# A change to a kernel

A Trainium2 kernel in raw Bass. Each change is traced through the code before it is run; then its result is given, and at the end why.

## The inputs

The reference program's inputs, by name, type and shape:

~~~text
L0_attn_a_x: float32 [4, 1024, 256]
L0_attn_a_w_qkv: float32 [256, 768]
L0_attn_a_b_qkv: float32 [768]
L0_attn_a_w_out: float32 [256, 256]
L0_attn_a_b_out: float32 [256]
L0_attn_b_log_dt: float32 [256]
L0_attn_b_A_real_log: float32 [256, 64]
L0_attn_b_A_imag: float32 [256, 64]
L0_attn_b_C_real: float32 [256, 64]
L0_attn_b_C_imag: float32 [256, 64]
L0_attn_b_D: float32 [256]
L0_attn_b_W_out: float32 [256, 512]
L0_attn_b_b_out: float32 [512]
L0_ffn_w_gate: float32 [704, 256]
L0_ffn_w_up: float32 [704, 256]
L0_ffn_w_down: float32 [256, 704]
~~~

## The kernel

This version passes the check below. Parts that the changes do not touch are left out, as marked.

~~~python
from contextlib import ExitStack
import numpy as np
import concourse.bass as bass
from concourse import mybir
F32 = mybir.dt.float32
BF16 = mybir.dt.bfloat16
I32 = mybir.dt.int32
ALU = mybir.AluOpType
ACT = mybir.ActivationFunctionType
AX = mybir.AxisListType
P = 128
BATCH, SEQ, D = 4, 1024, 256
DT = D // P
TPB = SEQ // P
NT = BATCH * TPB
HEADS, HD = 16, 16
HALF_WINDOW = 32
QW = 32
KW = QW + 2 * HALF_WINDOW
WPT = P // QW
VC = HD + 1
FIRST_REGION = 48128
FF = 704
FFT = -(-FF // P)
BLOCK = 16
XB, HB = D // BLOCK, FF // BLOCK
WB = HB + XB
WN = FF + D
AHEAD = 4
WSTEPS = NT + AHEAD
WIDE = 512
NARROW = FF - WIDE
MODES = 64
CH = 64
CPT = P // CH
SUB = CH // 2
NCHUNK = SEQ // CH
LA, LB = 32, 32
HC = 16
GN = HC * LB
GCH = D // HC
ROW = SEQ + P
TW = SEQ + CH
G, RING = 2, 6
CPB = 8
EPS = 1e-5
NEG = -1e30
TWO22 = float(2 ** 22)
CLAMP = 1.5 * TWO22
TIE = 1.0 - 2.0 ** -22
MAGIC = 1.5 * 2 ** 23
TWO_PI = 6.283184
B_QKV, B_OUT, B_S4 = 0, 3 * D, 4 * D
LEAD = 6
UNITS = 4 * NT
HALVES = NT // 4
class Signals(dict):
    def __init__(self, nc, ctx):
        super().__init__()
        self.nc, self.ctx = nc, ctx
    def __missing__(self, name):
        self[name] = self.ctx.enter_context(self.nc.semaphore(name))
        return self[name]
class Count:
    def __init__(self):
        self.value = 0
    def up(self):
        self.value += 1
        return self.value
def hybrid_block_kernel(nc, a, out):
    pe, act, dve, pool, sp = nc.tensor, nc.scalar, nc.vector, nc.gpsimd, nc.sync
    with ExitStack() as ctx:
        s = Signals(nc, ctx)
        def sb(name, shape, dt, where=ctx):
            return where.enter_context(nc.sbuf_tensor(name, shape, dt))
        def dram(name, shape, dt):
            return nc.dram_tensor(name, shape, dt, kind="Internal").ap()
        banks = ctx.enter_context(nc.psum_tensor("banks", [P, 8, 512], F32))
# ... lines 79 to 94 left out
        mv = sb("mv", [P, 6, 2], F32)
        rstd = sb("rstd", [P, 6, 1], F32)
        nbias = sb("nbias", [P, 6, 1], F32)
        kern_rev = dram("kern_rev", [D, 2, ROW], BF16)
        qk_rows = dram("qk_rows", [2, 2, 2, HEADS, HD, SEQ // 2], BF16)
# ... lines 100 to 129 left out
        def ffn_buffers(tag, own):
            return dict(val=[sb(f"{tag}_val{i}", [P, WN], F32, own) for i in range(3)],
                        sc=[sb(f"{tag}_sc{i}", [P, 3, WB], F32, own) for i in range(3)],
                        wT=[sb(f"{tag}_wT{i}", [P, 2, 8, P], BF16, own) for i in range(3)])
        with ExitStack() as own:
            ffn1 = ffn_buffers("f1", own)
            sp_xn = [sb(f"sp_xn{i}", [P, D], F32, own) for i in range(2)]
            sp_xh = [sb(f"sp_xh{i}", [P, 2, D], BF16, own) for i in range(2)]
        with ExitStack() as own:
            y = sb("s4_y", [P, NT, D], F32, own)
# ... lines 140 to 142 left out
        PR, PT = 5, 3
        with ExitStack() as own:
# ... lines 145 to 147 left out
            Q = sb("q_stack", [P, HEADS // 2, SEQ], BF16, own)
            K = sb("k_stack", [P, 2, HEADS // 2, SEQ + 2 * HALF_WINDOW], BF16, own)
# ... lines 150 to 157 left out
        with ExitStack() as own:
            X = sb("s4_x", [P, BATCH * NCHUNK, 2, D], BF16, own)
            T = [sb(f"s4_t{i}", [P, G, TW + SUB], BF16, own) for i in range(RING)]
# ... lines 161 to 163 left out
        B_T, B_AV, B_O, B_X, B_QK, B_G = 2, 3, 4, 5, 6, 7
        B_GATE, B_UP, B_GU, B_H0, B_H1, B_D, B_MAG, B_Z = 0, 1, 2, 3, 4, 5, 6, 3
        mag = banks[:, B_MAG:B_MAG + 2, :].rearrange("p b n -> p (b n)")
        def step_of(c):
            f, k = divmod(c, WSTEPS)
            return f, k, slice(0 if k >= AHEAD else FF, WN if k < NT else FF)
        def x_step(m):
            return m // NT * WSTEPS + m % NT
        def matmul3(o, lhs, rhs, start, stop):
            pe.matmul(o, lhs[0], rhs[0], start=start, stop=False)
            pe.matmul(o, lhs[0], rhs[1], start=False, stop=False)
            return pe.matmul(o, lhs[1], rhs[0], start=False, stop=stop)
        def by_tile(bank):
            return bank.rearrange("p (c t) -> p c t", c=DT)
        STEPS = range(-LEAD, NT + 2)
        GEN0, WQ0, PERIOD = 24, 24, 8
        def gen_at(slot):
            c, j = divmod(slot - GEN0, PERIOD)
            return (c, j) if 0 <= c < GCH else (None, None)
        WJOBS = [(r, min(P, FF - r * P)) for r in range(FFT)] + [(r, P) for r in range(DT)]
        def wq_at(slot):
            w, j = divmod(slot - WQ0, PERIOD)
            return (w, j) if 0 <= w < len(WJOBS) else (None, None)
        def wq_rounds(w):
            return w if w <= FFT else FFT + 2 * (w - FFT)
        def wq_parts(w, half):
            r, rows = WJOBS[w]
            if w < FFT:
                return [(c * 2 + g, g * D + c * P, P) for c in range(DT) for g in range(2)]
            chunks = range(4) if half == 0 else range(4, FFT)
            return [(c - 4 * half, c * P, min(P, FF - c * P)) for c in chunks]
        def wq_copies(w, half, v):
            r, rows = WJOBS[w]
            bank = banks[:, B_G, :].rearrange("p (q t) -> p q t", t=P)
            if w < FFT:
                return [(wgu[:, v, :, :, r * P:r * P + rows],
                         bank.rearrange("p (c g) t -> p c g t", c=DT)[:, :, :, 0:rows])]
            if half == 0:
                return [(wdn[:, v, 0:4, r * P:(r + 1) * P], bank)]
            return [(wdn[:, v, 4, r * P:(r + 1) * P], bank[:, 0, :]),
                    (wdn[0:FF % P, v, 5, r * P:(r + 1) * P], bank[0:FF % P, 1, :])]
# ... lines 205 to 308 left out
        def wq_loaded(w):
            return 32 * (w + 1) if w < FFT else 32 * FFT + 16 * (w + 1 - FFT)
        def pool_program():
            step = Count()
            def settle(ins):
                ins.then_inc(s["pool_step"], 1)
                pool.wait_ge(s["pool_step"], step.up())
            pool.memset(zeros[:], 0.0).then_inc(s["zeros"], 1)
            for t in (ident, flip, identb, minus_one, wmask):
                settle(pool.memset(t[:], 0.0))
            settle(pool.memset(ones3[:], 1.0))
            settle(pool.memset(mhalf[:], -0.5))
            for t, base, stride in ((ident, 0, -1), (identb, 0, -1), (flip, 1 - P, 1)):
                settle(pool.affine_select(out=t[:], in_=t[:], compare_op=ALU.not_equal, fill=1.0, base=base,
                                          pattern=[[stride, P]], channel_multiplier=1))
            settle(pool.affine_select(out=minus_one[:], in_=minus_one[:], compare_op=ALU.not_equal, fill=-1.0, base=0,
                                      pattern=[[-1, P]], channel_multiplier=1))
            for v in range(3):
                for g in range(WPT):
                    rows = wmask[QW * g:QW * (g + 1), v, :]
                    settle(pool.affine_select(out=rows, in_=rows, compare_op=ALU.is_ge, fill=NEG, base=0,
                                              pattern=[[1, KW]], channel_multiplier=-1))
                    settle(pool.affine_select(out=rows, in_=rows, compare_op=ALU.is_ge, fill=NEG,
                                              base=2 * HALF_WINDOW, pattern=[[-1, KW]], channel_multiplier=1))
            settle(pool.memset(wmask[0:QW, 0, 0:HALF_WINDOW], NEG))
            settle(pool.memset(wmask[P - QW:P, 2, KW - HALF_WINDOW:KW], NEG))
            for b in range(2):
                for e in (0, SEQ + HALF_WINDOW):
                    settle(pool.memset(K[:, b, :, e:e + HALF_WINDOW], 0.0))
            for i in range(2):
                settle(pool.memset(vt[i][:], 1.0))
            settle(pool.memset(wdn[FF % P:P, :, FFT - 1, :], 0.0))
            for t, v in ((half_re[0:64, 0:1], 1.0), (half_re[64:P, 0:1], 0.0), (half_re[0:64, 1:2], 0.0),
                         (half_re[64:P, 1:2], 1.0), (ph[:, 0:1], 0.25), (ph[:, 1:2], 0.25 * TWO_PI),
                         (ph[0:64, 2:3], 0.25), (ph[64:P, 2:3], 0.0), (ph[0:64, 3:4], 0.25 * TWO_PI),
                         (ph[64:P, 3:4], 0.0), (e31[:], 0.0), (drow[:], 0.0), (e31[:, LA - 1:LA], 1.0)):
                settle(pool.memset(t, v))
            settle(pool.iota(cnti[:], pattern=[[-1, LB]], base=LB - 1, channel_multiplier=0))
            pool.memset(stats[:], 0.0).then_inc(s["const"], 1)
            for k in STEPS:
                for u in range(4):
                    slot = 4 * (k + LEAD) + u
                    if u == 0 and k + LEAD < NT:
                        pool_rstd(k + LEAD, (k + LEAD) % 2, "at_aggr", "at_rstd", step)
                    pool_wq(slot)
                    pool_gen(slot)
            for f in range(2):
                for k in range(-AHEAD, NT + 4):
                    c = f * WSTEPS + k + AHEAD
                    if 0 <= k + AHEAD < NT:
                        m = f * NT + k + AHEAD
                        pool_rstd(m, 2 + m % 2, "f_aggr", "f_rstd", step)
                    if f == 0 and 0 <= k - 4 < NT:
                        pool_rstd(k - 4, 4 + k % 2, "sp_aggr", "sp_rstd", step)
                    if -AHEAD <= k - 1 < NT:
                        pool_scale(c - 1)
                        pool_unit(c - 1)
        def pool_rstd(n, slot, aggr, done, step):
            pool.wait_ge(s[aggr], n + 1)
            if done == "f_rstd" and n >= 2:
                pool.wait_ge(s["f_norm"], n - 1)
            if done == "sp_rstd" and n >= 2:
                pool.wait_ge(s["sp_norm"], n - 1)
            pool.tensor_scalar(rstd[:, slot, :], mv[:, slot, 1:2], EPS, None, ALU.add).then_inc(s["pool_step"], 1)
            pool.wait_ge(s["pool_step"], step.up())
            if done == "at_rstd":
                pool.tensor_tensor(rstd[:, slot, :], rstd[:, slot, :], mhalf[:], ALU.pow).then_inc(s[done], 1)
                return
            pool.tensor_tensor(rstd[:, slot, :], rstd[:, slot, :], mhalf[:], ALU.pow).then_inc(s["pool_step"], 1)
            pool.wait_ge(s["pool_step"], step.up())
            pool.tensor_scalar(nbias[:, slot, :], mv[:, slot, 0:1], rstd[:, slot, :], -1.0, ALU.mult, ALU.mult
                               ).then_inc(s[done], 1)
        def pool_wq(slot):
            w, j = wq_at(slot)
            if j == 3:
                r, rows = WJOBS[w]
                n = 2 * D if w < FFT else FF
                nb = n // BLOCK
                mag = wq_mag[0:rows, 0:n].rearrange("p (n k) -> p n k", k=BLOCK)
                pool.wait_ge(s["wq_quant"], w + 1)
                pool.tensor_tensor(mag, mag, wq_sc[0:rows, 0:nb].unsqueeze(2).to_broadcast([rows, nb, BLOCK]), ALU.mult
                                   ).then_inc(s["wq_unit"], 1)
        def pool_gen(slot):
            c, j = gen_at(slot)
            if c is None:
                return
            hs = slice(c * HC, (c + 1) * HC)
            v3 = lambda t: t[:].rearrange("p (h b) -> p h b", b=LB)
            by_h = lambda t: t[:, hs].unsqueeze(2).to_broadcast([P, HC, LB])
            by_b = cnt[:].unsqueeze(1).to_broadcast([P, HC, LB])
            if j == 0:
                if c == 0:
                    pool.wait_ge(s["gen_setup"], 1)
                else:
                    pool.wait_ge(s["kern_mm"], c)
                pool.tensor_tensor(v3(g_a), by_h(f), by_b, ALU.mult).then_inc(s["gen_a"], 1)
                pool.tensor_tensor(v3(g_P), by_h(f32), by_b, ALU.mult).then_inc(s["gen_p"], 1)
                pool.tensor_tensor(v3(g_mag), by_h(dre), by_b, ALU.mult)
                pool.tensor_tensor(v3(g_k), by_h(dre32), by_b, ALU.mult).then_inc(s["gen_mag"], 1)
            if j == 5:
                pool.wait_ge(s["d_in"], 16)
                pool.tensor_copy(drow[:, :, LB - 1:LB], dvec[:, hs].unsqueeze(2)).then_inc(s["gen_d"], 1)
        def pool_scale(c):
            f, k, cols = step_of(c)
            b, i = ffn[f], c % 3
            blocks = slice(cols.start // BLOCK, cols.stop // BLOCK)
            nb = blocks.stop - blocks.start
            val = b["val"][i][:, cols].rearrange("p (n k) -> p n k", k=BLOCK)
            pool.wait_ge(s["f_recip"], c + 1)
            pool.tensor_tensor(val, val, b["sc"][i][:, 2, blocks].unsqueeze(2).to_broadcast([P, nb, BLOCK]), ALU.mult
                               ).then_inc(s["f_scaled"], 1)
            pool.tensor_scalar(b["sc"][i][:, 1, blocks], b["sc"][i][:, 0, blocks], 1.0 / 6.0, 1e-12, ALU.mult, ALU.max
                               ).then_inc(s["f_units"], 1)
        def pool_unit(c):
            f, k, cols = step_of(c)
            b, i = ffn[f], c % 3
            blocks = slice(cols.start // BLOCK, cols.stop // BLOCK)
            nb = blocks.stop - blocks.start
            val = b["val"][i][:, cols].rearrange("p (n k) -> p n k", k=BLOCK)
            pool.wait_ge(s["f_units"], c + 1)
            pool.wait_ge(s["f_quant"], c + 1)
            pool.tensor_tensor(val, val, b["sc"][i][:, 1, blocks].unsqueeze(2).to_broadcast([P, nb, BLOCK]), ALU.mult
                               ).then_inc(s["f_unit"], 1)
        def act_program():
            for k in STEPS:
                for u in range(4):
                    act_slot(k, u, 4 * (k + LEAD) + u)
            for k in range(-AHEAD, NT + 4):
                act_feed(0, k)
                if 0 <= k - 4 < NT:
                    n = k - 4
                    act.wait_ge(s["sp_rstd"], n + 1)
                    if n >= 2:
                        act.wait_ge(s["sp_low"], n - 1)
                        act.wait_ge(s[f"x_spread{n % 2}"], 128 * (n // 2))
                    act.activation(sp_xn[n % 2][:], x[:, n, :], ACT.Identity, bias=nbias[:, 4 + n % 2, :],
                                   scale=rstd[:, 4 + n % 2, :]).then_inc(s["sp_norm"], 1)
                    act.wait_ge(s["sp_norm"], n + 1)
                    act.activation(sp_xh[n % 2][:, 0, :], sp_xn[n % 2][:], ACT.Copy).then_inc(s["sp_high"], 1)
            for b in range(D // CPB):
                for g in range(4 * b, 4 * b + 4):
                    act_double(g + 4)
                if b == 0:
                    continue
                act_gelu(b - 1)
            act_gelu(D // CPB - 1)
            for k in range(-AHEAD - 2, NT + 4):
                act_feed(1, k)
        def act_feed(f, k):
            c = f * WSTEPS + k + AHEAD
            if -AHEAD <= k - 3 < NT:
                act_low(c - 3)
            if 0 <= k + AHEAD < NT:
                act_norm(f * NT + k + AHEAD)
            if 0 <= k < NT:
                act_silu(f * NT + k)
            if f == 1 and 0 <= k + AHEAD + 2 < NT:
                act_y_high(k + AHEAD + 2)
            if f == 1 and 0 <= k + AHEAD + 1 < NT:
                act_gate(k + AHEAD + 1)
            if -AHEAD <= k - 1 < NT:
                act_abs(c - 1)
            if -AHEAD <= k - 2 < NT:
                act_high(c - 2)
        def act_y_high(n):
            act.wait_ge(s["y_turned"], n + 1)
            if n >= 2:
                act.wait_ge(s["z"], n - 1)
            act.activation(yT[n % 2][:, 0], by_tile(banks[:, B_D, D:2 * D]), ACT.Copy).then_inc(s["y_high"], 1)
        def act_gate(n):
            act.wait_ge(s["z"], n + 1)
            if n >= 2:
                act.wait_ge(s["gated"], n - 1)
            act.activation(sg[n % 2][:], banks[:, B_Z, D:2 * D], ACT.Tanh, scale=0.5).then_inc(s["sigmoid"], 1)
        def act_slot(k, u, slot):
            U = 4 * k + u
            p = k + LEAD
            if slot in W_SLOTS:
                i = W_SLOTS.index(slot)
                dst, c = WPIECES[i]
                act.wait_ge(s[f"plain_in{i % 3}"], 16 * (i // 3 + 1))
                act.activation(dst[:, 0, :, c:c + D], plain[i % 3][:], ACT.Copy).then_inc(s["w_high"], 1)
            if 0 <= U - 1 < UNITS:
                act.wait_ge(s["centred"], U)
                act.activation(pr[(U - 1) % PR][:], pr[(U - 1) % PR][:], ACT.Exp, scale=float(HD) ** -0.5
                               ).then_inc(s["exp"], 1)
            if 0 <= U - 2 < UNITS:
                act.wait_ge(s["turned"], U - 1)
                if U - 2 >= PT:
                    act.wait_ge(s["av"], U - 1 - PT)
                act.activation(pT[(U - 2) % PT][:], banks[0:KW, B_T, :].rearrange("p (h t) -> p h t", h=4), ACT.Copy
                               ).then_inc(s["probs_T"], 1)
            if u == 0 and 0 <= k - 2 < NT:
                n = k - 2
                act.wait_ge(s["o_turned"], n + 1)
                if n >= 2:
                    act.wait_ge(s["out_proj"], n - 1)
                act.activation(oT[n % 2][:, 0], by_tile(banks[:, B_O, 0:D]), ACT.Copy).then_inc(s["o_high"], 1)
            if u == 0 and 0 <= p - 1 < NT:
                n = p - 1
                pos = (n % 4) * P
                act.wait_ge(s["qk_proj"], n + 1)
                if n >= 4:
                    act.wait_ge(s["qk_out"], 128 * (n // 4))
                act.activation(qk[:, :, :, 0, pos:pos + P], banks[:, B_QK, :].rearrange("p (w c t) -> p w c t", w=2, c=DT),
                               ACT.Copy).then_inc(s["qk_high"], 1)
                act.wait_ge(s["v_proj"], n + 1)
                act.wait_ge(s["const"], 1)
                if n >= 2:
                    act.wait_ge(s[f"v_row{n % 2}"], 16 * (n // 2))
                act.activation(vt[n % 2][:, :, 0:HD], banks[:, B_X, D:2 * D].rearrange("p (h d) -> p h d", h=HEADS),
                               ACT.Copy).then_inc(s["v_copied"], 1)
            if u == 2 and p < NT:
                act.wait_ge(s["x_turned"], p + 1)
                if p >= 2:
                    act.wait_ge(s["v_proj"], p - 1)
                act.activation(at_xT[p % 2][:, 0], by_tile(banks[:, B_X, 0:D]), ACT.Copy).then_inc(s["x_high"], 1)
            act_wq(slot)
            act_gen(slot)
        def act_wq(slot):
            w, j = wq_at(slot)
            if j == 1:
# ... lines 531 to 533 left out
                if w:
                    act.wait_ge(s["wq_turned"], wq_rounds(w))
                act.activation(wq_mag[0:rows, 0:n], wq_val[0:rows, 0:n], ACT.Abs, scale=TWO22).then_inc(s["wq_abs"], 1)
            if j == 4 or (j == 5 and w >= FFT):
                half = j - 4
# ... lines 539 to 541 left out
                for dst, src in wq_copies(w, half, 0):
                    ins = act.activation(dst, src, ACT.Copy)
                ins.then_inc(s["wq_high"], 1)
        def act_gen(slot):
            c, j = gen_at(slot)
            if slot == GEN_SINES:
                act.wait_ge(s["gen_turns"], 1)
                act.activation(er[:], er[:], ACT.Sin, bias=ph[:, 1:2], scale=-TWO_PI)
                act.activation(ei[:], ei[:], ACT.Sin, scale=-TWO_PI).then_inc(s["gen_sines"], 1)
            if j == 3:
                act.wait_ge(s["gen_mag"], c + 1)
                act.activation(g_mag[:], g_mag[:], ACT.Exp)
                act.activation(g_k[:], g_k[:], ACT.Exp)
                act.wait_ge(s["gen_turns"], c + 2)
                act.activation(g_Q[:], g_Q[:], ACT.Sin, bias=ph[:, 3:4], scale=-TWO_PI)
                act.activation(g_cos[:], g_cos[:], ACT.Sin, bias=ph[:, 1:2], scale=-TWO_PI)
                act.activation(g_sin[:], g_sin[:], ACT.Sin, scale=-TWO_PI).then_inc(s["gen_sines"], 1)
            if j == 6:
                act.wait_ge(s["kern_mm"], c + 1)
                if c >= 2:
                    act.wait_ge(s[f"kern_out{c % 2}"], 32 * (c // 2))
                act.activation(kh[c % 2][:, 0, :], banks[0:LA, B_G, :], ACT.Copy).then_inc(s["kern_high"], 1)
        def act_silu(m):
            c = x_step(m) + AHEAD
            val = ffn[m // NT]["val"][c % 3]
            act.wait_ge(s["f_gate"], m + 1)
            act.wait_ge(s["f_turned"], c - 2)
            act.activation(val[:, WIDE:FF], banks[:, B_GU, 0:NARROW], ACT.Silu).then_inc(s["f_silu_n"], 1)
            act.activation(val[:, 0:WIDE], banks[:, B_GATE, :], ACT.Silu).then_inc(s["f_silu"], 1)
        def act_norm(m):
            c = x_step(m)
            act.wait_ge(s["f_rstd"], m + 1)
            if c >= 3:
                act.wait_ge(s["f_turned"], c - 2)
            if m == 0:
                act.wait_ge(s["kern_low"], GCH)
                for i in range(2):
                    act.wait_ge(s[f"kern_out{i}"], 16 * GCH)
            if m == NT:
                act.wait_ge(s["conv"], D // G)
            act.activation(ffn[m // NT]["val"][c % 3][:, FF:WN], x[:, m % NT, :], ACT.Identity,
                           bias=nbias[:, 2 + m % 2, :], scale=rstd[:, 2 + m % 2, :]).then_inc(s["f_norm"], 1)
        def act_abs(c):
            f, k, cols = step_of(c)
            act.wait_ge(s["f_scaled"], c + 1)
            if c:
                act.wait_ge(s["f_quant"], c)
            act.activation(mag[:, cols], ffn[f]["val"][c % 3][:, cols], ACT.Abs, scale=TWO22).then_inc(s["f_abs"], 1)
        def turned(c):
            f, k, cols = step_of(c)
            return ([(B_H0, 0, 4)] if k >= AHEAD else []) + [(B_H1, 4 if k >= AHEAD else 6, 8 if k < NT else 6)]
        def act_high(c):
            f, k, cols = step_of(c)
            act.wait_ge(s["f_turned"], c + 1)
            if k >= 3:
                act.wait_ge(s["f_up"], f * NT + min(k - 2, NT))
            if k >= AHEAD + 3:
                act.wait_ge(s["f_down"], f * NT + k - AHEAD - 2)
            for bank, c0, c1 in turned(c):
                o = banks[:, bank, (c0 % 4) * P:(c0 % 4 + c1 - c0) * P]
                ins = act.activation(ffn[f]["wT"][c % 3][:, 0, c0:c1].rearrange("p c t -> p (c t)"), o, ACT.Copy)
            ins.then_inc(s["f_high"], 1)
        def act_low(c):
            f, k, cols = step_of(c)
            act.wait_ge(s["f_rest"], c + 1)
            for bank, c0, c1 in turned(c):
                o = banks[:, bank, (c0 % 4) * P:(c0 % 4 + c1 - c0) * P]
                ins = act.activation(ffn[f]["wT"][c % 3][:, 1, c0:c1].rearrange("p c t -> p (c t)"), o, ACT.Copy)
            ins.then_inc(s["f_low"], 1)
        def act_double(g):
            if g < D // G and g % 8 == 7:
                act.wait_ge(s[f"ring{g % RING}"], 32 * (g // RING + 1))
                t = T[g % RING]
                act.activation(t[CH:P, :, 0:TW], t[0:CH, :, SUB:SUB + TW], ACT.Copy).then_inc(s["doubled_act"], 1)
        def act_gelu(b):
            dst = y[:, :, b * CPB:(b + 1) * CPB].rearrange("p n c -> p c n")
            act.wait_ge(s["summed"], b + 1)
            act.activation(dst, dst, ACT.Gelu_apprx_tanh).then_inc(s["gelu"], 1)
        dve_step = Count()
        def dve_program():
            setup = dve_gen_setup()
            for k in STEPS:
                for u in range(4):
                    slot = 4 * (k + LEAD) + u
                    dve_slot(k, u, slot)
                    for _ in range(SETUP_PER_SLOT):
                        next(setup, None)
            for k in range(-AHEAD, NT + 4):
                c = k + AHEAD
                if 0 <= k - 4 < NT:
                    dve_resid(k - 4)
                    dve_stats(k - 4, 4 + k % 2, "sp_aggr", ("f_res", k - 3))
                if k + AHEAD < NT:
                    dve_stats(k + AHEAD, 2 + k % 2, "f_aggr", ("a_res", k + AHEAD + 1))
                if 0 <= k < NT:
                    dve_h(k)
                if -AHEAD <= k - 1 < NT:
                    dve_quant(c - 1)
                if 0 <= k - 4 < NT:
                    n = k - 4
                    dve.wait_ge(s["sp_high"], n + 1)
                    dve.tensor_tensor(sp_xh[n % 2][:, 1, :], sp_xn[n % 2][:], sp_xh[n % 2][:, 0, :], ALU.subtract
                                      ).then_inc(s["sp_low"], 1)
                if k < NT:
                    dve_scales(c)
            for g in range(4):
                dve_double(g)
            for b in range(D // CPB):
                for g in range(4 * b, 4 * b + 4):
                    dve_double(g + 4)
                if b:
                    dve_sum(b - 1)
            dve_sum(D // CPB - 1)
            for k in range(-AHEAD - 2, NT + 4):
                c = WSTEPS + k + AHEAD
                if 0 <= k - 4 < NT:
                    dve_resid(NT + k - 4)
                if 0 <= k + AHEAD < NT:
                    dve_stats(NT + k + AHEAD, 2 + k % 2, "f_aggr", ("gate_res", k + AHEAD + 1))
                n = k + AHEAD + 2
                if 0 <= n < NT:
                    dve.wait_ge(s["y_high"], n + 1)
                    dve.tensor_tensor(yT[n % 2][:, 1], by_tile(banks[:, B_D, D:2 * D]), yT[n % 2][:, 0], ALU.subtract
                                      ).then_inc(s["y_low"], 1)
                n = k + AHEAD + 1
                if 0 <= n < NT:
                    dve.wait_ge(s["sigmoid"], n + 1)
                    dve.scalar_tensor_tensor(out=sg[n % 2][:], in0=sg[n % 2][:], scalar=1.0, in1=banks[:, B_Z, 0:D],
                                             op0=ALU.add, op1=ALU.mult).then_inc(s["gated"], 1)
                    dve.wait_ge(s["gated"], n + 1)
                    dve.scalar_tensor_tensor(out=x[:, n, :], in0=sg[n % 2][:], scalar=0.5, in1=x[:, n, :],
                                             op0=ALU.mult, op1=ALU.add).then_inc(s["gate_res"], 1)
                if 0 <= k < NT:
                    dve_h(NT + k)
                if -AHEAD <= k - 1 < NT:
                    dve_quant(c - 1)
                if -AHEAD <= k < NT:
                    dve_scales(c)
        def dve_stats(n, slot, done, ready):
            if ready:
                dve.wait_ge(s[ready[0]], ready[1])
            dve.bn_stats(stats[:, slot, :], x[:, n % NT, :]).then_inc(s["dve_step"], 1)
            dve.wait_ge(s["dve_step"], dve_step.up())
            if done == "f_aggr" and n >= 2:
                dve.wait_ge(s["f_rstd"], n - 1)
            if done == "sp_aggr" and n >= 2:
                dve.wait_ge(s["sp_rstd"], n - 1)
            dve.bn_aggr(mv[:, slot, :], stats[:, slot, :]).then_inc(s[done], 1)
        def dve_slot(k, u, slot):
            U = 4 * k + u
            p = k + LEAD
            if slot == 1:
                dve_bias_split()
            if slot - 1 in W_SLOTS:
                i = W_SLOTS.index(slot - 1)
                dst, c = WPIECES[i]
                dve.wait_ge(s["w_high"], i + 1)
                dve.tensor_tensor(dst[:, 1, :, c:c + D], plain[i % 3][:], dst[:, 0, :, c:c + D], ALU.subtract
                                  ).then_inc(s["w_low"], 1)
            if u == 3 and 0 <= k - 1 < NT:
                n = k - 1
                o = banks[:, B_AV, 0:HEADS * VC].rearrange("p (h c) -> p h c", h=HEADS)
                dve.wait_ge(s["av"], 4 * (n + 1))
                dve.reciprocal(rs[:, n % 2, :].unsqueeze(2), o[:, :, HD:VC]).then_inc(s["dve_step"], 1)
                dve.wait_ge(s["dve_step"], dve_step.up())
                if n >= 2:
                    dve.wait_ge(s["o_turned"], n - 1)
                dve.tensor_tensor(oh[n % 2][:], o[:, :, 0:HD], rs[:, n % 2, :].unsqueeze(2).to_broadcast([P, HEADS, HD]),
                                  ALU.mult).then_inc(s["heads_out"], 1)
            if 0 <= U < UNITS:
                i = U % PR
                scores = banks[:, U % 2, 0:4 * KW].rearrange("p (h k) -> p h k", h=4)
                dve.wait_ge(s["scores"], U + 1)
                dve.tensor_reduce(mx[:, i, :], scores, AX.X, ALU.max).then_inc(s["dve_step"], 1)
                dve.wait_ge(s["dve_step"], dve_step.up())
                if U >= PR:
                    dve.wait_ge(s["turned"], U + 1 - PR)
                dve.tensor_tensor(pr[i][:], scores, mx[:, i, :].unsqueeze(2).to_broadcast([P, 4, KW]), ALU.subtract
                                  ).then_inc(s["centred"], 1)
            if u == 0 and 0 <= p - 1 < NT:
                pos = ((p - 1) % 4) * P
                dve.wait_ge(s["qk_high"], p)
                dve.tensor_tensor(qk[:, :, :, 1, pos:pos + P], banks[:, B_QK, :].rearrange("p (w c t) -> p w c t", w=2, c=DT),
                                  qk[:, :, :, 0, pos:pos + P], ALU.subtract).then_inc(s["qk_low"], 1)
            if u == 0 and p < NT:
                if p == 0:
                    dve.wait_ge(s["const"], 1)
                dve_stats(p, p % 2, "at_aggr", (f"x_in{p // 4}", 16))
            if u == 1 and 0 <= k - 2 < NT:
                n = k - 2
# ... lines 732 to 734 left out
            if u == 1 and p < NT:
                dve.wait_ge(s["at_rstd"], p + 1)
                if p >= 2:
                    dve.wait_ge(s["x_turned"], p - 1)
                dve.tensor_scalar(at_xn[p % 2][:], x[:, p, :], mv[:, p % 2, 0:1], rstd[:, p % 2, :],
                                  ALU.subtract, ALU.mult).then_inc(s["at_norm"], 1)
            if u == 2 and 0 <= k - 2 < NT:
                n = k - 2
                dve.wait_ge(s["out_proj"], n + 1)
                dve.tensor_tensor(x[:, n, :], banks[:, B_O, D:2 * D], x[:, n, :], ALU.add).then_inc(s["a_res"], 1)
            if u == 2 and p < NT:
                dve.wait_ge(s["x_high"], p + 1)
# ... lines 747 to 750 left out
        def dve_bias_split():
            dve.wait_ge(s["b_in"], 48)
            for k in range(3):
                dve.tensor_copy(bpart[:, k, :], bcol[:]).then_inc(s["dve_step"], 1)
                dve.wait_ge(s["dve_step"], dve_step.up())
                if k < 2:
                    dve.tensor_tensor(bcol[:], bcol[:], bpart[:, k, :], ALU.subtract).then_inc(s["dve_step"], 1)
                    dve.wait_ge(s["dve_step"], dve_step.up())
            dve.memset(mx[:, 0, :], 0.0).then_inc(s["b_split"], 1)
# ... lines 760 to 803 left out
            def near_zero(dst, turns, phase, done):
                dve.tensor_scalar(dst, turns, phase, MAGIC, ALU.add, ALU.add).then_inc(s["dve_step"], 1)
                dve.wait_ge(s["dve_step"], dve_step.up())
                dve.scalar_tensor_tensor(out=dst, in0=dst, scalar=MAGIC, in1=turns, op0=ALU.subtract, op1=ALU.subtract
                                         ).then_inc(s[done], 1)
# ... lines 809 to 829 left out
        def dve_gen_setup():
            def settle(ins):
                ins.then_inc(s["dve_step"], 1)
                dve.wait_ge(s["dve_step"], dve_step.up())
# ... lines 834 to 914 left out
            yield dve.tensor_scalar(be[:], t1, -1.0, None, ALU.mult).then_inc(s["gen_setup"], 1)
        def dve_scales(c):
            f, k, cols = step_of(c)
            b, i = ffn[f], c % 3
            blocks = slice(cols.start // BLOCK, cols.stop // BLOCK)
            most, rec = b["sc"][i][:, 0, blocks], b["sc"][i][:, 2, blocks]
            if k < NT:
                dve.wait_ge(s["f_norm"], f * NT + k + 1)
            if k >= AHEAD:
                dve.wait_ge(s["f_h"], f * NT + k - AHEAD + 1)
            if c >= 3:
                dve.wait_ge(s["f_unit"], c - 2)
            dve.tensor_reduce(most, b["val"][i][:, cols].rearrange("p (n k) -> p n k", k=BLOCK), AX.X, ALU.max,
                              apply_absolute_value=True).then_inc(s["dve_step"], 1)
            dve.wait_ge(s["dve_step"], dve_step.up())
            dve.tensor_scalar(rec, most, 1.0 / 6.0 / TIE, 1e-12 / TIE, ALU.mult, ALU.max).then_inc(s["dve_step"], 1)
            dve.wait_ge(s["dve_step"], dve_step.up())
            dve.reciprocal(rec, rec).then_inc(s["f_recip"], 1)
        def dve_quant(c):
            f, k, cols = step_of(c)
            val = ffn[f]["val"][c % 3][:, cols]
            dve.wait_ge(s["f_abs"], c + 1)
            dve.scalar_tensor_tensor(out=val, in0=mag[:, cols], scalar=CLAMP, in1=val, op0=ALU.max, op1=ALU.add
                                     ).then_inc(s["dve_step"], 1)
            dve.wait_ge(s["dve_step"], dve_step.up())
            dve.scalar_tensor_tensor(out=val, in0=mag[:, cols], scalar=CLAMP, in1=val, op0=ALU.max, op1=ALU.subtract,
                                     reverse1=True).then_inc(s["f_quant"], 1)
        def dve_h(m):
            val = ffn[m // NT]["val"][(x_step(m) + AHEAD) % 3]
            dve.wait_ge(s["f_silu"], m + 1)
            dve.wait_ge(s["f_up_w"], m + 1)
            dve.tensor_tensor(val[:, 0:WIDE], banks[:, B_UP, :], val[:, 0:WIDE], ALU.mult)
            dve.wait_ge(s["f_up"], m + 1)
            dve.tensor_tensor(val[:, WIDE:FF], banks[:, B_GU, NARROW:2 * NARROW], val[:, WIDE:FF], ALU.mult
                              ).then_inc(s["f_h"], 1)
        def dve_resid(m):
            n = m % NT
            dve.wait_ge(s["f_down"], m + 1)
            dve.tensor_tensor(x[:, n, :], banks[:, B_D, 0:D], x[:, n, :], ALU.add).then_inc(s["f_res"], 1)
        def dve_double(g):
            if g < D // G and g % 8 != 7:
                t = T[g % RING]
                dve.wait_ge(s[f"ring{g % RING}"], 32 * (g // RING + 1))
                dve.tensor_copy(t[CH:P, :, 0:TW], t[0:CH, :, SUB:SUB + TW]).then_inc(s["doubled"], 1)
        def dve_sum(b):
            src = banks[:, b % 4, :].rearrange("p (c v n) -> p c n v", c=CPB, v=2)
            dst = y[:, :, b * CPB:(b + 1) * CPB].rearrange("p n c -> p c n")
            dve.wait_ge(s["conv"], CPB // G * (b + 1))
            dve.tensor_reduce(dst, src, AX.X, ALU.add).then_inc(s["summed"], 1)
        def pe_program():
            for k in STEPS:
                for u in range(4):
                    pe_slot(k, u, 4 * (k + LEAD) + u)
            for k in range(-AHEAD, NT + 3):
                c = k + AHEAD
                if 0 <= k < NT:
                    pe_gate(k)
                    pe_up(k)
                if -AHEAD <= k - 2 < NT:
                    pe_turn(c - 2)
                if 0 <= k - 3 < NT:
                    pe_down(k - 3)
                if -AHEAD <= k - 2 < NT:
                    pe_rest(c - 2)
            for b in range(D // CPB):
                pe_conv(b)
            for k in range(-AHEAD - 2, NT + 3):
                c = WSTEPS + k + AHEAD
                if 0 <= k < NT:
                    pe_gate(NT + k)
                n = k + AHEAD + 2
                if 0 <= n < NT:
                    if n == 0:
                        pe.wait_ge(s["gelu"], D // CPB)
                    else:
                        pe.wait_ge(s["y_low"], n)
                    if k >= 4:
                        pe.wait_ge(s["f_res"], NT + k - 3)
                    for cc in range(DT):
                        ins = pe.transpose(banks[:, B_D, D + cc * P:D + (cc + 1) * P], y[:, n, cc * P:(cc + 1) * P], flip[:])
                    ins.then_inc(s["y_turned"], 1)
                n = k + AHEAD + 1
                if 0 <= n < NT:
                    o = banks[:, B_Z, :]
                    pe.wait_ge(s["y_low"], n + 1)
                    if n:
                        pe.wait_ge(s["gated"], n)
                    else:
                        pe.wait_ge(s["w_low"], 6)
                    if k >= -1:
                        pe.wait_ge(s["f_low"], c - 2)
                    pe.matmul(o, ones3[:], bias3[:, B_S4:B_S4 + 2 * D], start=True, stop=False)
                    for cc in range(DT):
                        ins = matmul3(o, (yT[n % 2][:, 0, cc], yT[n % 2][:, 1, cc]), (ws4[:, 0, cc], ws4[:, 1, cc]),
                                      False, cc == DT - 1)
                    ins.then_inc(s["z"], 1)
                if 0 <= k < NT:
                    pe_up(NT + k)
                if -AHEAD <= k - 2 < NT:
                    if 0 <= n < NT:
                        pe.wait_ge(s["gated"], n + 1)
                    pe_turn(c - 2)
                if 0 <= k - 3 < NT:
                    if 0 <= n + 1 < NT:
                        pe.wait_ge(s["y_low"], n + 2)
                    pe_down(NT + k - 3)
                if -AHEAD <= k - 2 < NT:
                    pe_rest(c - 2)
        def pe_slot(k, u, slot):
            U = 4 * k + u
            p = k + LEAD
            if slot in PAR_SLOTS:
                i = PAR_SLOTS.index(slot)
                if i == 0:
                    pe.wait_ge(s["const"], 1)
                pe.wait_ge(s["par_in"], 64 * (i + 1))
                if i:
                    pe.wait_ge(s["par_moved"], i)
                for j in range(2):
                    for t in range(DT):
                        ins = pe.transpose(banks[:, B_G, j * D + t * P:j * D + (t + 1) * P],
                                           par[:, j, t].rearrange("p a n -> p (a n)"), ident[:])
                ins.then_inc(s["par_turned"], 1)
            if 0 <= U < UNITS:
                pe_scores(U)
            if u == 0 and 0 <= k - 2 < NT:
                n = k - 2
                pe.wait_ge(s["heads_out"], n + 1)
                if n:
                    pe.wait_ge(s["a_res"], n)
                flat = oh[n % 2][:].rearrange("p h d -> p (h d)")
                for c in range(DT):
# ... lines 1047 to 1056 left out
            if 0 <= U - 2 < UNITS:
                V = U - 2
# ... lines 1059 to 1168 left out
        def pe_gate(m):
            pe.wait_ge(s["f_low"], x_step(m) + 1)
            if m == 0:
                pe.wait_ge(s["wq_low"], wq_rounds(len(WJOBS)))
            else:
                pe.wait_ge(s["f_h"], m)
            pe_gate_up(m, 0, banks[:, B_GU, 0:NARROW], WIDE)
            pe_gate_up(m, 0, banks[:, B_GATE, :], 0).then_inc(s["f_gate"], 1)
        def pe_up(m):
            pe_gate_up(m, 1, banks[:, B_UP, :], 0).then_inc(s["f_up_w"], 1)
            pe.wait_ge(s["f_silu_n"], m + 1)
            pe_gate_up(m, 1, banks[:, B_GU, NARROW:2 * NARROW], WIDE).then_inc(s["f_up"], 1)
        def pe_gate_up(m, w, o, c0):
            xT = ffn[m // NT]["wT"][x_step(m) % 3]
            cols = slice(c0, c0 + o.shape[1])
            for c in range(DT):
                ins = matmul3(o, (xT[:, 0, 6 + c], xT[:, 1, 6 + c]), [wgu[:, v, c, w, cols] for v in range(2)],
                              c == 0, c == DT - 1)
            return ins
# ... lines 1188 to 1200 left out
        def pe_rest(c):
            f, k, cols = step_of(c)
            pe.wait_ge(s["f_high"], c + 1)
            for bank, c0, c1 in turned(c):
                o = banks[:, bank, (c0 % 4) * P:(c0 % 4 + c1 - c0) * P]
                ins = pe.matmul(o, minus_one[:], ffn[f]["wT"][c % 3][:, 0, c0:c1].rearrange("p c t -> p (c t)"),
                                start=False, stop=True, skip_group_check=True)
            ins.then_inc(s["f_rest"], 1)
        def pe_down(m):
            c = x_step(m) + AHEAD
            hT = ffn[m // NT]["wT"][c % 3]
            pe.wait_ge(s["f_low"], c + 1)
            if m:
                pe.wait_ge(s["f_res"], m)
            for q in range(FFT):
                n = min(P, FF - q * P)
                ins = matmul3(banks[:, B_D, 0:D], [hT[0:n, v, q] for v in range(2)], [wdn[0:n, v, q] for v in range(2)],
                              q == 0, q == FFT - 1)
            ins.then_inc(s["f_down"], 1)
        def pe_conv(b):
            Xv = X[:].rearrange("p (b j) v d -> p v b j d", b=BATCH)
            if b == 0:
                pe.wait_ge(s["x_spread0"], 128 * (NT // 2))
                pe.wait_ge(s["x_spread1"], 128 * (NT // 2))
            if b >= 4:
                pe.wait_ge(s["summed"], b - 3)
            for h in range(b * CPB, (b + 1) * CPB):
                g = h // G
                if h % G == 0:
                    if g % 8 == 7:
                        pe.wait_ge(s["doubled_act"], g // 8 + 1)
                    else:
                        pe.wait_ge(s["doubled"], 7 * (g // 8) + g % 8 + 1)
                bank = banks[:, b % 4, (h % CPB) * 64:(h % CPB + 1) * 64].rearrange("p (v b i) -> p v b i", v=2, b=BATCH)
                for w in [0, -1] + list(range(1, NCHUNK - 1)):
                    i0 = max(0, -(-w // 2))
                    j0 = CPT * i0 - w
                    u = SEQ - P - CH * w
                    ins = pe.matmul(bank[:, :, :, i0:TPB], T[g % RING][:, h % G, u:u + P],
                                    Xv[:, :, :, j0:j0 + CPT * (TPB - i0) - 1:CPT, h], start=(w == 0), stop=True,
                                    skip_group_check=True)
                if h % G == G - 1:
                    ins.then_inc(s["conv"], 1)
        WPIECES = [(wqkv, 0), (wqkv, D), (wqkv, 2 * D), (wout, 0), (ws4, 0), (ws4, D)]
        W_SLOTS = [0, 1, 2, 8, 10, 12]
        PAR_SLOTS = [1, 3]
        SETUP_PER_SLOT = 5
        GEN_SINES = 10
        def sp_rest():
            for n in range(NT):
                if n == 0:
                    sp.wait_ge(s["a_res"], NT)
                sp.wait_ge(s["sp_low"], n + 1)
                for j in range(CPT):
                    for q in range(CH // SUB):
                        for v in range(2):
                            r0 = j * CH + q * SUB
                            sp.dma_start(X[q * CH + v * SUB:q * CH + (v + 1) * SUB, CPT * n + j, :, :],
                                         sp_xh[n % 2][r0:r0 + SUB, :, :]).then_inc(s[f"x_spread{n % 2}"], 16)
                if n == 0:
                    for i in range(2):
# ... lines 1262 to 1268 left out
            for n in range(NT):
                sp.wait_ge(s["f_res"], NT + n + 1)
                sp.dma_start(xout[:, n, :], x[:, n, :]).then_inc(s["stored"], 16)
            sp.wait_ge(s["stored"], 16 * NT)
        def sp_load(g):
            for v in range(2):
                src = bass.AP(tensor=kern_rev.tensor, offset=kern_rev.offset + (g * G * 2 + v) * ROW,
                              ap=[[1, SUB], [2 * ROW, G], [1, TW + SUB]])
                sp.dma_start(T[g % RING][v * SUB:(v + 1) * SUB], src).then_inc(s[f"ring{g % RING}"], 16)
# ... lines 1278 to 1283 left out
_INS = {"x": "L0_attn_a_x", "w_qkv": "L0_attn_a_w_qkv", "b_qkv": "L0_attn_a_b_qkv", "w_out": "L0_attn_a_w_out",
# ... lines 1285 to 1288 left out
def kernel(**inputs):
# ... lines 1290 to 1293 left out
    for short, name in _INS.items():
        v = np.ascontiguousarray(inputs[name])
        arrays[f"in_{short}"] = v
        aps[short] = nc.dram_tensor(f"in_{short}", v.shape, mybir.dt.from_np(v.dtype), kind="ExternalInput").ap()
    out = nc.dram_tensor("out_x", (BATCH, SEQ, D), F32, kind="ExternalOutput").ap()
# ... lines 1299 to 1302 left out
~~~

## The check

Each version is built for the chip and then run in the instruction-level simulator with its race detector on. The run must end, and the outputs must be finite and agree with the reference within bounds. A version can fail by a data race, a semaphore race, a deadlock, NaN or inf, wrong values, a read of memory that it has not written, or a refusal by the build. The simulator fills memory that was never written with NaN and refuses most reads of bytes that still belong to an earlier tile.

## Change 1, to the kernel above

~~~diff
--- before.py
+++ after.py
@@ -353,16 +353,17 @@
                     pool_wq(slot)
                     pool_gen(slot)
             for f in range(2):
-                for k in range(-AHEAD, NT + 4):
+                for k in range(-AHEAD - 2, NT + 4):
                     c = f * WSTEPS + k + AHEAD
-                    if 0 <= k + AHEAD < NT:
-                        m = f * NT + k + AHEAD
+                    if -AHEAD <= k < NT:
+                        pool_scale(c)
+                    if -AHEAD <= k - 1 < NT:
+                        pool_unit(c - 1)
+                    if 0 <= k + AHEAD + 2 < NT:
+                        m = f * NT + k + AHEAD + 2
                         pool_rstd(m, 2 + m % 2, "f_aggr", "f_rstd", step)
                     if f == 0 and 0 <= k - 4 < NT:
                         pool_rstd(k - 4, 4 + k % 2, "sp_aggr", "sp_rstd", step)
-                    if -AHEAD <= k - 1 < NT:
-                        pool_scale(c - 1)
-                        pool_unit(c - 1)
         def pool_rstd(n, slot, aggr, done, step):
             pool.wait_ge(s[aggr], n + 1)
             if done == "f_rstd" and n >= 2:
@@ -433,18 +434,8 @@
             for k in STEPS:
                 for u in range(4):
                     act_slot(k, u, 4 * (k + LEAD) + u)
-            for k in range(-AHEAD, NT + 4):
+            for k in range(-AHEAD - 1, NT + 5):
                 act_feed(0, k)
-                if 0 <= k - 4 < NT:
-                    n = k - 4
-                    act.wait_ge(s["sp_rstd"], n + 1)
-                    if n >= 2:
-                        act.wait_ge(s["sp_low"], n - 1)
-                        act.wait_ge(s[f"x_spread{n % 2}"], 128 * (n // 2))
-                    act.activation(sp_xn[n % 2][:], x[:, n, :], ACT.Identity, bias=nbias[:, 4 + n % 2, :],
-                                   scale=rstd[:, 4 + n % 2, :]).then_inc(s["sp_norm"], 1)
-                    act.wait_ge(s["sp_norm"], n + 1)
-                    act.activation(sp_xh[n % 2][:, 0, :], sp_xn[n % 2][:], ACT.Copy).then_inc(s["sp_high"], 1)
             for b in range(D // CPB):
                 for g in range(4 * b, 4 * b + 4):
                     act_double(g + 4)
@@ -452,24 +443,35 @@
                     continue
                 act_gelu(b - 1)
             act_gelu(D // CPB - 1)
-            for k in range(-AHEAD - 2, NT + 4):
+            for k in range(-AHEAD - 3, NT + 2):
                 act_feed(1, k)
         def act_feed(f, k):
             c = f * WSTEPS + k + AHEAD
-            if -AHEAD <= k - 3 < NT:
-                act_low(c - 3)
-            if 0 <= k + AHEAD < NT:
-                act_norm(f * NT + k + AHEAD)
             if 0 <= k < NT:
                 act_silu(f * NT + k)
+            if f == 1 and 0 <= k + AHEAD + 3 < NT:
+                act_y_high(k + AHEAD + 3)
             if f == 1 and 0 <= k + AHEAD + 2 < NT:
-                act_y_high(k + AHEAD + 2)
-            if f == 1 and 0 <= k + AHEAD + 1 < NT:
-                act_gate(k + AHEAD + 1)
-            if -AHEAD <= k - 1 < NT:
-                act_abs(c - 1)
+                act_gate(k + AHEAD + 2)
             if -AHEAD <= k - 2 < NT:
                 act_high(c - 2)
+            if 0 <= k + AHEAD + 1 < NT:
+                act_norm(f * NT + k + AHEAD + 1)
+            if f == 0 and 0 <= k - 5 < NT:
+                act_spread(k - 5)
+            if -AHEAD <= k - 2 < NT:
+                act_low(c - 2)
+            if -AHEAD <= k < NT:
+                act_abs(c)
+        def act_spread(n):
+            act.wait_ge(s["sp_rstd"], n + 1)
+            if n >= 2:
+                act.wait_ge(s["sp_low"], n - 1)
+                act.wait_ge(s[f"x_spread{n % 2}"], 128 * (n // 2))
+            act.activation(sp_xn[n % 2][:], x[:, n, :], ACT.Identity, bias=nbias[:, 4 + n % 2, :],
+                           scale=rstd[:, 4 + n % 2, :]).then_inc(s["sp_norm"], 1)
+            act.wait_ge(s["sp_norm"], n + 1)
+            act.activation(sp_xh[n % 2][:, 0, :], sp_xn[n % 2][:], ACT.Copy).then_inc(s["sp_high"], 1)
         def act_y_high(n):
             act.wait_ge(s["y_turned"], n + 1)
             if n >= 2:
@@ -626,24 +628,26 @@
                     dve_slot(k, u, slot)
                     for _ in range(SETUP_PER_SLOT):
                         next(setup, None)
-            for k in range(-AHEAD, NT + 4):
+            for k in range(-AHEAD - 2, NT + 5):
                 c = k + AHEAD
-                if 0 <= k - 4 < NT:
-                    dve_resid(k - 4)
-                    dve_stats(k - 4, 4 + k % 2, "sp_aggr", ("f_res", k - 3))
-                if k + AHEAD < NT:
-                    dve_stats(k + AHEAD, 2 + k % 2, "f_aggr", ("a_res", k + AHEAD + 1))
                 if 0 <= k < NT:
                     dve_h(k)
+                if -AHEAD <= k < NT:
+                    dve_scales(c)
                 if -AHEAD <= k - 1 < NT:
                     dve_quant(c - 1)
-                if 0 <= k - 4 < NT:
-                    n = k - 4
+                if 0 <= k - 5 < NT:
+                    n = k - 5
                     dve.wait_ge(s["sp_high"], n + 1)
                     dve.tensor_tensor(sp_xh[n % 2][:, 1, :], sp_xn[n % 2][:], sp_xh[n % 2][:, 0, :], ALU.subtract
                                       ).then_inc(s["sp_low"], 1)
-                if k < NT:
-                    dve_scales(c)
+                if 0 <= k - 4 < NT:
+                    dve_resid(k - 4)
+                if 0 <= k + AHEAD + 2 < NT:
+                    m = k + AHEAD + 2
+                    dve_stats(m, 2 + m % 2, "f_aggr", ("a_res", m + 1))
+                if 0 <= k - 4 < NT:
+                    dve_stats(k - 4, 4 + k % 2, "sp_aggr", ("f_res", k - 3))
             for g in range(4):
                 dve_double(g)
             for b in range(D // CPB):
@@ -652,18 +656,14 @@
                 if b:
                     dve_sum(b - 1)
             dve_sum(D // CPB - 1)
-            for k in range(-AHEAD - 2, NT + 4):
+            for k in range(-AHEAD - 3, NT + 4):
                 c = WSTEPS + k + AHEAD
-                if 0 <= k - 4 < NT:
-                    dve_resid(NT + k - 4)
-                if 0 <= k + AHEAD < NT:
-                    dve_stats(NT + k + AHEAD, 2 + k % 2, "f_aggr", ("gate_res", k + AHEAD + 1))
-                n = k + AHEAD + 2
+                n = k + AHEAD + 3
                 if 0 <= n < NT:
                     dve.wait_ge(s["y_high"], n + 1)
                     dve.tensor_tensor(yT[n % 2][:, 1], by_tile(banks[:, B_D, D:2 * D]), yT[n % 2][:, 0], ALU.subtract
                                       ).then_inc(s["y_low"], 1)
-                n = k + AHEAD + 1
+                n = k + AHEAD + 2
                 if 0 <= n < NT:
                     dve.wait_ge(s["sigmoid"], n + 1)
                     dve.scalar_tensor_tensor(out=sg[n % 2][:], in0=sg[n % 2][:], scalar=1.0, in1=banks[:, B_Z, 0:D],
@@ -673,10 +673,15 @@
                                              op0=ALU.mult, op1=ALU.add).then_inc(s["gate_res"], 1)
                 if 0 <= k < NT:
                     dve_h(NT + k)
+                if -AHEAD <= k < NT:
+                    dve_scales(c)
                 if -AHEAD <= k - 1 < NT:
                     dve_quant(c - 1)
-                if -AHEAD <= k < NT:
-                    dve_scales(c)
+                if 0 <= k - 4 < NT:
+                    dve_resid(NT + k - 4)
+                n = k + AHEAD + 2
+                if 0 <= n < NT:
+                    dve_stats(NT + n, 2 + n % 2, "f_aggr", ("gate_res", n + 1))
         def dve_stats(n, slot, done, ready):
             if ready:
                 dve.wait_ge(s[ready[0]], ready[1])
@@ -978,11 +983,11 @@
                     pe_rest(c - 2)
             for b in range(D // CPB):
                 pe_conv(b)
-            for k in range(-AHEAD - 2, NT + 3):
+            for k in range(-AHEAD - 3, NT + 3):
                 c = WSTEPS + k + AHEAD
                 if 0 <= k < NT:
                     pe_gate(NT + k)
-                n = k + AHEAD + 2
+                n = k + AHEAD + 3
                 if 0 <= n < NT:
                     if n == 0:
                         pe.wait_ge(s["gelu"], D // CPB)
@@ -993,7 +998,7 @@
                     for cc in range(DT):
                         ins = pe.transpose(banks[:, B_D, D + cc * P:D + (cc + 1) * P], y[:, n, cc * P:(cc + 1) * P], flip[:])
                     ins.then_inc(s["y_turned"], 1)
-                n = k + AHEAD + 1
+                n = k + AHEAD + 2
                 if 0 <= n < NT:
                     o = banks[:, B_Z, :]
                     pe.wait_ge(s["y_low"], n + 1)
~~~

### Trace

1. The hunks, in the diff's order, with NT=32, AHEAD=4, WSTEPS=36:
- Pool loop: starts at k=-6. Order is now `pool_scale(c)`, `pool_unit(c - 1)`, rstd for m=k+6, then the sp rstd. Touches `val`, `sc`, `rstd`, `nbias`.
- ACT f=0 loop: k=-5..36. The spread code moves into `act_spread`.
- ACT f=1 loop and `act_feed`: k=-7..33. Order is silu(k), y_high(k+7), gate(k+6), high(k+2), norm(k+5), spread(k-5), low(k+2), abs(k+4).
- DVE f=0 loop: k=-6..36. Order is h, scales, quant, sp_low(k-5), resid(k-4), stats(k+6), sp stats.
- DVE f=1 loop: k=-7..35. Order is y_low(k+7), gate pair (k+6), h, scales, quant, resid, stats(k+6).
- PE f=1 loop: starts at k=-7. The y transposes use n=k+7 (bank 5) and z uses n=k+6 (bank 3).

2. Coverage of f=0. Spread(31) falls at ACT k=36 and sp_low(31) at DVE k=36, and both ranges end there. Sp rstd(31) is at Pool k=35. Low(35) is at ACT k=33 and abs(35) at k=31. Every step is still issued once.

3. Slot parity. DVE stats use `2 + m % 2`, Pool `2 + m % 2`, ACT `2 + m % 2`; the spread uses `4 + n % 2` with n=k-5, while its producers use `4 + k % 2` with n=k-4, the same parity as their n. Reuse is held by `dve.wait_ge(s["f_rstd"], n - 1)` and `pool.wait_ge(s["f_norm"], n - 1)`: for m=2, f_norm 1 comes from norm(0) at ACT k=-5. That is reachable, since rstd(0) is at Pool k=-6.

4. Can f=0 lock at its start? DVE k=-6 and -5 issue stats(0) and stats(1). ACT k=-5 runs norm(0), with the `kern_low` and `kern_out` waits still in front of it. DVE k=-4 runs scales(0) after `f_norm` 1, Pool k=-4 runs scale(0), and ACT k=-4 ends with abs(0), which needs f_scaled 1. Quant(0) comes at DVE k=-3 and unit(0) at Pool k=-3. The turn of step 0 is at PE k=-2, and high, rest and low follow there. The chain goes forward.

5. A middle trip of f=0, k=10. PE gate(10) needs f_low 11, and low(10) is at ACT k=8. Silu(10) needs f_turned 12, and turn(11) is at PE k=9. Scales(14) needs f_h 11 from h(10), just before it, and f_unit 12 from Pool k=8. Quant(13) needs abs(13) from ACT k=9. Norm(15) needs f_turned 13, from PE k=10 before down. PE down(7) needs f_res 7, that is resid(6) at DVE k=10, behind sp_low(5). Sp_low(5) waits for spread(5) at ACT k=10, which stands before `act_low`; so it does not wait for PE's `pe_rest`, which follows down. No cycle appears here. The internal waits of `pe_turn` are left out.

6. Buffer reuse. `act_norm` writes val slot c%3 after f_turned c-2, and `act_abs` rewrites `mag` after f_quant c. Does running scale(c) before unit(c-1) on Pool harm `sc`? Scale(c) first waits f_recip c+1, and DVE raises that after `dve.wait_ge(s["f_unit"], c - 2)`, so slot c%3 is free. `pool_unit` keeps its own waits on `f_units` and `f_quant`.

7. The removed inline ACT block carried waits on sp_rstd, sp_low, x_spread and sp_norm. `act_spread` has all four. PE's conv takes banks 0..3 after x_spread, which follows sp_low(31), hence spread(31), issued on ACT after low(35). ScalarE's queue is strict FIFO by the Trainium skill's PSUM page, and the old bank 3 reads sit ahead of that increment.

8. f=1, bank 3 (z and H0 share it). z(k+6) waits `gated` k+6 and, from k=-1, `f_low` c-2; low(local k+1) is at ACT k-1. `pe_turn` follows `pe.wait_ge(s["gated"], n + 1)` with n=k+6, the new z index. The `gated` waits moved with the index and the `f_low` wait stays as it was, so bank 3 stays ordered.

9. f=1, bank 5 (down in columns 0:D, y in D:2D). `pe_down` waits `y_low` n+2 with n=k+6, so y_low(k+7), matching the new transposes. The other direction is `if k >= 4: pe.wait_ge(s["f_res"], NT + k - 3)` ahead of the transposes, and the diff leaves it. Does DVE still supply that count in time? `f_res` rises only in `dve_resid`: f=0 gives 32, and `dve_resid(NT + j)` gives 33+j. So NT+k-3 needs `dve_resid(NT + k - 4)`, issued in DVE's iteration k.

10. Before the change that resid opened DVE's iteration. Now the iteration opens with `dve.wait_ge(s["y_high"], n + 1)` at n=k+7, and resid comes after quant. Run k=3 first. PE transposes n=10 with no f_res wait (k<4); y_high(10) and y_low(10) follow; PE reaches down(32) after y_low 11. DVE k=3 issues no resid, since k-4 is negative. f_res stands at 32.

11. Run k=4. PE: n=11, y_low 11 is met, then `f_res` >= 33 is needed before the transposes that raise `y_turned` to 12. DVE k=4: n=11, waits `y_high` >= 12 before anything else. ACT k=4: `act_y_high(11)` waits `y_turned` >= 12. The only source of f_res 33 is `dve_resid(32)`, later in this same DVE iteration. So PE waits for DVE's resid, DVE for ACT's y_high, ACT for PE's transposes: a closed ring. Could DVE have reached resid(32) earlier? Its condition `0 <= k - 4` first holds at k=4, and nothing lets a wait on its queue be passed.

12. Does anything escape the ring through a changed index? With the old pair, DVE's iteration 4 issued resid(32) before y_low(10), so the wait was met; the new order turns the unchanged wait into a self-dependence. It happens on every timing, since all three waits are counts with one producer each.

13. Remaining f=1 places. Norm(32) still waits `conv` D//G. The gate pair writes x[:, n] before stats of that n, behind `gate_res`. ACT's range ends at k=33, enough for high(35) and low(35). No other fault stands out in the printed lines.

14. Weighing: the first feed-forward pass and the convolution are forecast to run through, and the second pass to stop at k=4 with PE at f_res 33, DVE at y_high 12 and ACT at y_turned 12. No race found in the printed lines comes earlier. The forecast is a deadlock.

Verdict before the run: it deadlocks (chance of passing: 3 in 100).

### Result

The version deadlocked.

~~~text
DeadlockException: Deadlock detected!
simulate(): machine quiescent with 14 timeline(s) still parked — deadlock:
  Core 0: DVE waits for ACT, ACT waits for PE, PE waits for DVE.
  Core 0: DVE is stuck at I-9246 (TensorTensor, kernel.py:664): y_high (Sem209) is 11 and must be >= 12. ACT I-5160 (Activation, kernel.py:479) would add 1, but comes 1 instruction after I-5159, where ACT is stuck; 20 more instructions would add to it.
  Core 0: ACT is stuck at I-5159 (EventSemaphore, just before kernel.py:479): y_turned (Sem208) is 11 and must be >= 12. PE I-23985 (Matmult, kernel.py:999) would add 1, but comes 1 instruction after I-23984, where PE is stuck; 20 more instructions would add to it.
  Core 0: PE is stuck at I-23984 (Matmult, ker
~~~

## Trying a fix

Steps 9 to 11 found this ring. Line 664 is DVE's `y_low` subtraction, needing `y_high` 12; line 479 is ACT's `act_y_high`, needing `y_turned` 12; PE's cut line 999 is the transpose, whose `f_res` 33 only the later `dve_resid(32)` supplies. That residual must reopen the iteration.

~~~diff
--- before.py
+++ after.py
@@ -659,4 +659,6 @@
             for k in range(-AHEAD - 3, NT + 4):
                 c = WSTEPS + k + AHEAD
+                if 0 <= k - 4 < NT:
+                    dve_resid(NT + k - 4)
                 n = k + AHEAD + 3
                 if 0 <= n < NT:
@@ -678,6 +680,4 @@
                 if -AHEAD <= k - 1 < NT:
                     dve_quant(c - 1)
-                if 0 <= k - 4 < NT:
-                    dve_resid(NT + k - 4)
                 n = k + AHEAD + 2
                 if 0 <= n < NT:
~~~

At DVE k, `dve_resid(NT + k - 4)` now needs only `pe_down` from PE's trip k-1, whose `y_low` and `gated` counts come from DVE's trip k-1 or earlier. PE then gets `f_res` NT+k-3 before its transposes, and bank 5 stays ordered. No count or space total changes. The remaining risk is a later fault that the stop at k=4 hid, above all in `pe_turn`, whose lines are left out; passing is likely. Chance of passing: 88 in 100.

The patched version passed the check.

The run confirms that the ring is gone and that nothing behind it fails in the simulator; the patched version was not run on a chip. The patch cures the fault. It gives up one part of the change: the second pass's residual no longer follows scales and quant. The message is cut before it names PE's semaphore, and its 999 is printed on ACT's line, for I-23985, one instruction past where PE is stuck. That PE waits there for `f_res` 33 is read from the printed code, and "PE waits for DVE" agrees with it.

## Why change 1 failed

The rule comes from the code: a wait cannot be met by an instruction behind it on the same queue, nor by one that itself depends on such an instruction. Before the change the residual call opened DVE's iteration, ahead of the `y_high` wait, and that order alone protected PE's unchanged `f_res` wait. The Trainium skill's hang guide names unsatisfiable semaphore waits as a cause of hangs, so a chip would hang too (not run).

The trace in hindsight. The forecast was right. Step 11 decided it, with steps 9 and 10 supplying the counts. Step 5 noted the left-out waits of `pe_turn`, and its doubt did not bear on the ring. The run got through the first pass and the convolution, as step 14 forecast. The patched version passed with only the second pass's residual call moved, so the rest of the reordering, which steps 2 to 8 examine, passes in the simulator, the left-out waits of `pe_turn` included.

To carry over. When a loop body on one engine is reordered, take each increment that now stands behind a wait it used to precede, and find who waits for its count, in that trip or another. If the wait ahead of the increment can be met only after that waiter has gone on, directly or through other engines, a ring closes.
